# A change to a kernel

A Trainium2 kernel in Tile for eight cores. Each change is traced through the code before it is run; then its result is given, and at the end why.

## The inputs

From the reference program:

~~~python
kernel_name = 'mk_flamingo_gated_d1_seqx_r8_892359'
~~~

The reference program's inputs, by name, type and shape, before any split over the cores:

~~~text
x: bfloat16 [4, 256, 256]
ctx_512: bfloat16 [4, 256, 64]
g_xattn: bfloat16 [1]
g_ffn: bfloat16 [1]
L0_xattn_W: bfloat16 [1, 128]
L0_xattn_b: bfloat16 [1]
L0_ffn_w_router: bfloat16 [256, 32]
L0_ffn_corr_bias: bfloat16 [32]
L0_ffn_gate_w: bfloat16 [32, 256, 176]
L0_ffn_up_w: bfloat16 [32, 256, 176]
L0_ffn_down_w: bfloat16 [32, 176, 256]
L0_ffn_sh_gate_w: bfloat16 [256, 352]
L0_ffn_sh_up_w: bfloat16 [256, 352]
L0_ffn_sh_down_w: bfloat16 [352, 256]
~~~

## The kernel

This version passes the check below.

~~~python
import concourse.bass as bass
import concourse.tile as tile
from concourse import mybir
from concourse.libnrt import get_dma_mask_from_physical, logical_to_physical_core_id, PhysicalAddress
from concourse.masks import make_identity
ACT = mybir.ActivationFunctionType
ALU = mybir.AluOpType
AX = mybir.AxisListType
F32 = mybir.dt.float32
BF = mybir.dt.bfloat16
ET = mybir.EngineType
P = 128
H = 256
M = 176
NE = 32
TOK = 256
NCH = 11
BIG = 1.0e30
SPINS = (9, 2, 2, 1, 2, 1)
def input_shard_spec():
    tq = ("core_a", "core_b")
    return {
        "x": (tq, None, None),
        "ctx_512": (tq, None, None),
        "L0_ffn_gate_w": ("hbm", None, None),
        "L0_ffn_up_w": ("hbm", None, None),
        "L0_ffn_down_w": ("hbm", None, None),
        "L0_ffn_sh_gate_w": (None, "hbm"),
        "L0_ffn_sh_up_w": (None, "hbm"),
        "L0_ffn_sh_down_w": ("hbm", None),
    }
def sender_mask(arm, rank):
    base = arm.logical - arm.logical % 8
    dst = logical_to_physical_core_id(base, arm.node_id_4)
    return get_dma_mask_from_physical(logical_to_physical_core_id(base + rank, arm.node_id_4), dst)
def kernel(tc, ins, outs):
    nc = tc.nc
    out = outs[0]
    x_d = ins["x"]
    ctx_d = ins["ctx_512"]
    from contextlib import ExitStack
    with ExitStack() as es:
        cst = es.enter_context(tc.sbuf_pool(name="cst", bufs=1))
        wts = es.enter_context(tc.sbuf_pool(name="wts", bufs=1))
        act = es.enter_context(tc.sbuf_pool(name="act", bufs=1))
        wk = es.enter_context(tc.sbuf_pool(name="wk", bufs=5))
        ps = es.enter_context(tc.psum_pool(name="ps", bufs=7))
        pj = es.enter_context(tc.psum_pool(name="pj", bufs=1))
        e16 = nc.vector.snap((nc.vector.partition_id() % 2) * 16)
        f16 = nc.vector.snap(16 - e16)
        es.enter_context(tc.manual_schedule(engines={ET.PE, ET.Activation, ET.DVE, ET.Pool, ET.SP}))
        def bank(dt=F32, name="mm"):
            return ps.tile([P, 2, TOK], dt, name=name, tag="mm")
        identb = cst.tile([P, P], BF, name="identb")
        make_identity(nc, identb[:])
        x_sb = act.tile([P, 2, H], BF, name="x_sb")
        nc.sync.dma_start(out=x_sb[:], in_=x_d[0].rearrange("(t p) h -> p t h", p=P))
        ctx_sb = act.tile([P, 2, 64], BF, name="ctx_sb")
        nc.scalar.dma_start(out=ctx_sb[:], in_=ctx_d[0].rearrange("(t p) d -> p t d", p=P))
        gb = cst.tile([P, 3], BF, name="gb")
        for i, n in enumerate(("g_xattn", "g_ffn")):
            nc.gpsimd.dma_start(out=gb[:, i:i + 1], in_=ins[n][:].partition_broadcast(P))
        wcol = cst.tile([64, 2], BF, name="wcol")
        nc.sync.dma_start(out=wcol[:], in_=ins["L0_xattn_W"][:].rearrange("o (c p) -> p (o c)", p=64))
        nc.scalar.dma_start(out=gb[:, 2:3], in_=ins["L0_xattn_b"][:].partition_broadcast(P))
        cb_bias = cst.tile([P, NE], BF, name="cb_bias")
        wr = cst.tile([P, 2, NE], BF, name="wr")
        nc.gpsimd.dma_start(out=wr[:], in_=ins["L0_ffn_w_router"][:].rearrange("(p j) e -> p j e", j=2))
        nc.gpsimd.dma_start(out=cb_bias[:], in_=ins["L0_ffn_corr_bias"][:].partition_broadcast(P))
        shg = wts.tile([P, 2, M], BF, name="shg")
        nc.sync.dma_start(out=shg[:], in_=ins["L0_ffn_sh_gate_w"][:].rearrange("(p j) m -> p j m", j=2))
        shu = wts.tile([P, 2, M], BF, name="shu")
        nc.sync.dma_start(out=shu[:], in_=ins["L0_ffn_sh_up_w"][:].rearrange("(p j) m -> p j m", j=2))
        shc = wts.tile([P, 2, P], BF, name="shc")
        raw = {}
        wgt = {}
        for g in range(2):
            for nm, key in (("g", "L0_ffn_gate_w"), ("u", "L0_ffn_up_w")):
                wgt[nm, g] = wts.tile([P, 2, 8, M], BF, name=f"w{nm}{g}")
                src = ins[key][8 * g:8 * g + 8]
                if (nm, g) == ("u", 1):
                    for j in range(2):
                        nc.sync.dma_start(out=wgt[nm, g][:, j], in_=src.rearrange("e (p j) m -> j p e m", j=2)[j])
                else:
                    raw[nm, g] = wts.tile([P, 8, 2, M], BF, name=f"r{nm}{g}")
                    nc.sync.dma_start(out=raw[nm, g][:], in_=src.rearrange("e (p j) m -> p e j m", j=2))
        wd = []
        for g in range(2):
            c = wts.tile([P, NCH, H], BF, name=f"wd{g}")
            nc.sync.dma_start(out=c[:], in_=ins["L0_ffn_down_w"][8 * g:8 * g + 8].rearrange("e (q c) h -> (e q) c h", c=NCH))
            wd.append(c)
        shd = wts.tile([P, 2, H], BF, name="shd")
        nc.sync.dma_start(out=shd[:, 0, :], in_=ins["L0_ffn_sh_down_w"][0:P])
        nc.sync.dma_start(out=shd[:M - P, 1, :], in_=ins["L0_ffn_sh_down_w"][P:M])
        def reorder(copy, nm, g, j):
            copy(wgt[nm, g][:, j], raw[nm, g][:, :, j, :])
        warm = cst.tile([P, 1], F32, name="warm")
        nc.vector.memset(warm[:], 0.0)
        nc.scalar.activation(warm[:], warm[:], ACT.Silu)
        nhalf = cst.tile([P, 2], F32, name="nhalf")
        nc.vector.memset(nhalf[:], -0.5)
        onesb = cst.tile([P, TOK], BF, name="onesb")
        nc.vector.memset(onesb[:], -1.0 / 32.0)
        dyn = cst.tile([P, NE], F32, name="dyn")
        rv = [act.tile([P, 8, H], BF, name=f"rv{t}") for t in range(2)]
        recv = [r[:, 1:8, :] for r in rv]
        nc.vector.memset(recv[0], 0.0)
        nc.vector.memset(shc[:], 0.0)
        nc.vector.memset(dyn[:, bass.ds(e16, 1)], 0.0)
        nc.vector.memset(dyn[:, bass.ds(f16, 1)], 0.0)
        ident = cst.tile([P, P], F32, name="ident")
        nc.vector.tensor_copy(ident[:], identb[:])
        junk = pj.tile([P, TOK], F32, name="junk")
        def spin(n):
            for _ in range(n):
                nc.tensor.matmul(junk[:], onesb[:, 0:P], onesb[:], start=True, stop=True)
        spin(SPINS[0])
        tg = cst.tile([P, 2], F32, name="tg")
        nc.scalar.activation(tg[:], gb[:, 0:2], ACT.Tanh)
        pc = ps.tile([64, TOK], BF, name="pc", tag="mm")
        for t in range(2):
            nc.tensor.transpose(pc[:, t * P:(t + 1) * P], ctx_sb[:, t, :], identb[:])
        spin(SPINS[1])
        ctxT = act.tile([64, TOK], BF, name="ctxT")
        st1 = act.tile([P, 2, 6], F32, name="st1")
        mv1 = act.tile([P, 2, 2], F32, name="mv1")
        rs1 = act.tile([P, 2], F32, name="rs1")
        for t in range(2):
            nc.vector.bn_stats(st1[:, t, :], x_sb[:, t, :])
        for t in range(2):
            nc.vector.bn_aggr(mv1[:, t, :], st1[:, t, :])
        ve = act.tile([P, 2], F32, name="ve")
        nc.vector.tensor_scalar(ve[:, 0:1], mv1[:, 0, 1:2], 1e-5, None, ALU.add)
        nc.vector.tensor_copy(ctxT[:], pc[:])
        nc.vector.tensor_scalar(ve[:, 1:2], mv1[:, 1, 1:2], 1e-5, None, ALU.add)
        for t in range(2):
            nc.gpsimd.tensor_tensor(rs1[:, t:t + 1], ve[:, t:t + 1], nhalf[:, 0:1], ALU.pow)
        hb = cst.tile([P, 1], F32, name="hb")
        nc.vector.tensor_scalar(hb[:], gb[:, 2:3], 0.5, None, ALU.mult)
        tg4 = cst.tile([P, 1], F32, name="tg4")
        nc.vector.tensor_scalar(tg4[:], tg[:, 0:1], 0.4, None, ALU.mult)
        k03 = cst.tile([P, 1], F32, name="k03")
        nc.vector.tensor_scalar(k03[:], tg[:, 0:1], 0.3, None, ALU.mult)
        pi = ps.tile([P, 2], F32, name="pi", tag="mm")
        for t in range(2):
            nc.tensor.matmul(pi[:, t:t + 1], ctxT[:, t * P:(t + 1) * P], wcol[:, 0:1], start=True, stop=True)
        pz = ps.tile([P, TOK], F32, name="pz", tag="mm")
        nc.tensor.matmul(pz[:], wcol[:, 1:2].to_broadcast([64, P]), ctxT[:], start=True, stop=True)
        sb = act.tile([P, 2], F32, name="sb")
        s1 = act.tile([P, 2], F32, name="s1")
        y = act.tile([P, 2, H], F32, name="y")
        nc.vector.tensor_scalar(s1[:, 0:1], rs1[:, 0:1], tg4[:, 0:1], 1.0, ALU.mult, ALU.add)
        nc.vector.tensor_scalar(sb[:], pi[:], 0.5, hb[:, 0:1], ALU.mult, ALU.add)
        nc.vector.tensor_scalar(y[:, 0, :], x_sb[:, 0, :], s1[:, 0:1], None, ALU.mult)
        th = act.tile([P, 2, TOK], F32, name="th")
        sth = act.tile([P, 2], F32, name="sth")
        for t in range(2):
            nc.scalar.activation(th[:, t, :], pz[:], ACT.Tanh, bias=sb[:, t:t + 1], scale=0.5, accum_out=sth[:, t:t + 1])
        pm = ps.tile([P, NE], F32, name="pm", tag="mm")
        for j in range(2):
            nc.tensor.matmul(pm[:], onesb[:, 0:P], wr[:, j, :], start=(j == 0), stop=(j == 1))
        spin(SPINS[2])
        mx = act.tile([P, 2], F32, name="mx")
        z = act.tile([P, 2, H + 1], F32, name="z")
        nmean = act.tile([P, 2], F32, name="nmean")
        nk3 = cst.tile([P, 1], F32, name="nk3")
        nc.vector.tensor_scalar(nk3[:], tg[:, 0:1], -0.3 / H, None, ALU.mult)
        nc.vector.tensor_scalar(s1[:, 1:2], rs1[:, 1:2], tg4[:, 0:1], 1.0, ALU.mult, ALU.add)
        for t in range(2):
            nc.gpsimd.tensor_tensor(mx[:, t:t + 1], mv1[:, t, 0:1], s1[:, t:t + 1], ALU.mult)
            nc.gpsimd.tensor_scalar(nmean[:, t:t + 1], sth[:, t:t + 1], nk3[:, 0:1], mx[:, t:t + 1], ALU.mult, ALU.subtract)
            nc.gpsimd.tensor_scalar(z[:, t, H:H + 1], nmean[:, t:t + 1], -1.0, (1e-5 * H) ** 0.5, ALU.mult, ALU.add)
        nc.vector.scalar_tensor_tensor(z[:, 0, 0:H], th[:, 0, :], k03[:, 0:1], y[:, 0, :], ALU.mult, ALU.add)
        nc.vector.tensor_scalar(y[:, 1, :], x_sb[:, 1, :], s1[:, 1:2], None, ALU.mult)
        tf16 = cst.tile([P, 1], F32, name="tf16")
        nc.vector.tensor_scalar(tf16[:], tg[:, 1:2], 16.0, None, ALU.mult)
        nc.vector.scalar_tensor_tensor(z[:, 1, 0:H], th[:, 1, :], k03[:, 0:1], y[:, 1, :], ALU.mult, ALU.add)
        sq = act.tile([P, 2, H + 1], F32, name="sq")
        ssq = act.tile([P, 2], F32, name="ssq")
        ptf = [ps.tile([P, 2, P], F32, name=f"ptf{t}", tag="mm") for t in range(2)]
        for t in range(2):
            nc.scalar.activation(sq[:, t, :], z[:, t, :], ACT.Square, bias=nmean[:, t:t + 1], accum_out=ssq[:, t:t + 1])
            v = z[:, t, 0:H].rearrange("p (h j) -> p j h", j=2)
            for j in range(2):
                nc.tensor.transpose(ptf[t][:, j, :], v[:, j, :], ident[:])
            spin(SPINS[3 + t])
        wrc = cst.tile([P, 2, NE], F32, name="wrc")
        for d, o16 in ((0, e16), (16, f16)):
            nc.vector.scalar_tensor_tensor(wrc[:, :, d:d + 16], wr[:, :, bass.ds(o16, 16)], 8.0,
                                           pm[:, bass.ds(o16, 16)].unsqueeze(1).to_broadcast([P, 2, 16]), ALU.mult, ALU.add)
        rs2 = act.tile([P, 2], F32, name="rs2")
        xTf = act.tile([P, 2, 2, P], F32, name="xTf")
        for t in range(2):
            nc.gpsimd.tensor_tensor(rs2[:, t:t + 1], ssq[:, t:t + 1], nhalf[:, 0:1], ALU.pow)
            if t == 0:
                for w, o in ((shg, 0), (shu, 64)):
                    nc.gpsimd.tensor_copy(shc[:, :, o:o + M - P], w[:, :, P:M])
            (nc.vector.tensor_copy if t == 0 else nc.scalar.copy)(xTf[:, t], ptf[t][:])
        reorder(nc.gpsimd.tensor_copy, "g", 0, 0)
        def logits(t):
            for j in range(2):
                nc.tensor.matmul(pl[:, t, :], xTf[:, t, j, :], wrc[:, j, :], start=(j == 0), stop=(j == 1))
        xfb = act.tile([P, 2, H], BF, name="xfb")
        pt = [ps.tile([P, 2, P], BF, name=f"pt{t}", tag="mm") for t in range(2)]
        xT = act.tile([P, 2, TOK], BF, name="xT")
        for t in range(2):
            nc.vector.tensor_scalar(xfb[:, t, :], z[:, t, 0:H], nmean[:, t:t + 1], rs2[:, t:t + 1], ALU.add, ALU.mult)
            v = xfb[:, t, :].rearrange("p (h j) -> p j h", j=2)
            for j in range(2):
                nc.tensor.transpose(pt[t][:, j, :], v[:, j, :], identb[:])
            if t == 0:
                spin(SPINS[5])
        nc.scalar.copy(xT[:, :, 0:P], pt[0][:])
        reorder(nc.vector.tensor_copy, "g", 0, 1)
        nc.vector.tensor_copy(xT[:, :, P:TOK], pt[1][:])
        reorder(nc.vector.tensor_copy, "u", 0, 0)
        reorder(nc.vector.tensor_copy, "u", 0, 1)
        m1 = act.tile([P, 2], F32, name="m1")
        ntg = cst.tile([P, 1], F32, name="ntg")
        nc.vector.tensor_tensor(m1[:], mv1[:, :, 0], rs1[:], ALU.mult)
        nc.vector.tensor_scalar(ntg[:], tg[:, 0:1], -0.4, None, ALU.mult)
        s2 = act.tile([P, 2], F32, name="s2")
        nc.vector.tensor_scalar(s2[:], m1[:], ntg[:, 0:1], k03[:, 0:1], ALU.mult, ALU.add)
        sc = act.tile([P, 2, NE], F32, name="sc")
        nc.gpsimd.memset(recv[1], 0.0)
        cc = es.enter_context(tc.collective(replica_groups=[list(range(8))], shared_outs=[recv[0], recv[1]], sems=3))
        xhalf = act.tile([P, 2, H], F32, name="xhalf")
        for t in range(2):
            nc.gpsimd.tensor_scalar(xhalf[:, t, :], z[:, t, 0:H], s2[:, t:t + 1], 0.5, ALU.add, ALU.mult)
        hT = act.tile([P, 24, TOK], BF, name="hT")
        cb = act.tile([P, 2, TOK], BF, name="cb")
        def gw(k, j, nm):
            return wgt[nm, k // 11][:, j].rearrange("p e m -> p (e m)")[:, (k % 11)::11]
        st = {}
        def mm(q, nm):
            pp = bank(F32, "p" + nm)
            for i in range(2):
                for j in range(2):
                    nc.tensor.matmul(pp[:, i, :], gw(2 * q + i, j, nm), xT[:, j, :], start=(j == 0), stop=(j == 1))
            st[nm, q] = pp
        def silu(q):
            st["s", q] = wk.tile([P, 2, TOK], BF, name="s")
            nc.scalar.activation(st["s", q][:], st["g", q][:], ACT.Silu, scale=16.0)
        def gates(q):
            mm(q, "g")
            silu(q)
        def ups(q):
            mm(q, "u")
        def prod(q):
            u = wk.tile([P, 2, TOK], BF, name="u", bufs=8)
            nc.vector.tensor_tensor(u[:], st["u", q][:], st["s", q][:], ALU.mult)
            st["h", q] = u
        def prod_shared():
            n = M - P
            nc.vector.tensor_tensor(hT[:, 22, :], st["u", 11][:], st["s", 11][:, 0, :], ALU.mult)
            nc.vector.tensor_tensor(hT[:n, 23, :], st["g", 11][64:64 + n, 1, :], st["s", 11][:n, 1, :], ALU.mult)
        def comb_mul(q, eng):
            if q == 5:
                cbv = cb[:]
            else:
                cbv = cb[:, (2 * q) // 11:(2 * q) // 11 + 1, :].to_broadcast([P, 2, TOK])
            eng.tensor_tensor(hT[:, 2 * q:2 * q + 2, :], st["h", q][:], cbv, ALU.mult)
        cb5 = cst.tile([P, NE], F32, name="cb5")
        sfc = act.tile([P, 2, NE], F32, name="sfc")
        pr = act.tile([P, 16, 6], F32, name="pr")
        gs = act.tile([P, 16], F32, name="gs")
        g8 = act.tile([P, 2, 8], F32, name="g8")
        pen = act.tile([P, 16], F32, name="pen")
        sg = act.tile([P, 2, NE], F32, name="sg")
        msk = act.tile([P, 2, NE], F32, name="msk")
        m8 = act.tile([P, 2, 8], F32, name="m8")
        comb = act.tile([P, 2, 16], F32, name="comb")
        cl = act.tile([P, 2, 16, 16], BF, name="cl")
        def first(t):
            tt = slice(t * P, (t + 1) * P)
            for dst, w in ((pg11[:, 0, tt], shg), (pg11[:, 1, tt], shc), (pu11[:, tt], shu)):
                for j in range(2):
                    nc.tensor.matmul(dst, w[:, j, 0:P], xT[:, j, tt], start=(j == 0), stop=(j == 1))
        pg11 = bank(F32, "pg")
        pu11 = ps.tile([P, TOK], F32, name="pu11", tag="mm")
        st["g", 11], st["u", 11] = pg11, pu11
        first(0)
        first(1)
        silu(11)
        gates(0)
        pl = ps.tile([P, 2, NE], F32, name="pl", tag="mm")
        for t in range(2):
            logits(t)
            nc.scalar.activation(sc[:, t, :], pl[:, t, :], ACT.Tanh, scale=rs2[:, t:t + 1])
        prod_shared()
        ups(0)
        gates(1)
        for d, o16 in ((0, e16), (16, f16)):
            nc.vector.tensor_scalar(cb5[:, d:d + 16], cb_bias[:, bass.ds(o16, 16)], 0.5, None, ALU.add)
        nc.vector.tensor_scalar(sg[:], sc[:], 0.5, 0.5, ALU.mult, ALU.add)
        nc.vector.scalar_tensor_tensor(sfc[:], sc[:], 0.5, cb5[:].unsqueeze(1).to_broadcast([P, 2, NE]), ALU.mult, ALU.add)
        s4 = sfc[:].rearrange("p t (g k) -> p (t g) k", k=4)
        prod(0)
        nc.vector.tensor_tensor(pr[:, :, 0:3], s4[:, :, 0:3], s4[:, :, 1:4], ALU.add)
        nc.vector.tensor_tensor(pr[:, :, 3:5], s4[:, :, 0:2], s4[:, :, 2:4], ALU.add)
        nc.vector.tensor_tensor(pr[:, :, 5:6], s4[:, :, 0:1], s4[:, :, 3:4], ALU.add)
        nc.vector.tensor_reduce(gs[:], pr[:], AX.X, ALU.max)
        for t in range(2):
            nc.vector.max(g8[:, t, :], gs[:, 8 * t:8 * t + 8])
        for t in range(2):
            nc.vector.tensor_scalar(pen[:, 8 * t:8 * t + 8], gs[:, 8 * t:8 * t + 8], g8[:, t, 3:4], -BIG, ALU.is_lt, ALU.mult)
        reorder(nc.gpsimd.tensor_copy, "g", 1, 0)
        reorder(nc.gpsimd.tensor_copy, "g", 1, 1)
        ups(1)
        prod(1)
        nc.vector.tensor_tensor(msk[:].rearrange("p t (g k) -> p (t g) k", k=4), s4, pen[:].unsqueeze(2).to_broadcast([P, 16, 4]), ALU.add)
        for t in range(2):
            nc.vector.max(m8[:, t, :], msk[:, t, :])
        for t in range(2):
            nc.vector.scalar_tensor_tensor(comb[:, t, :], msk[:, t, 0:16], m8[:, t, 5:6], sg[:, t, 0:16], ALU.is_ge, ALU.mult)
        gates(2)
        ups(2)
        prod(2)
        nc.vector.tensor_copy(cl[:], comb[:].unsqueeze(3).to_broadcast([P, 2, 16, 16]))
        gates(3)
        ups(3)
        prod(3)
        gates(4)
        pcb = bank(F32, "pcb")
        for g in range(2):
            for t in range(2):
                nc.tensor.matmul(pcb[:, g, t * P:(t + 1) * P], cl[:, t, 8 * g:8 * g + 8, :].rearrange("p a b -> p (a b)"), identb[:], start=True, stop=True)
        nc.scalar.copy(cb[:], pcb[:])
        ups(4)
        prod(4)
        todo = [1, 3, 5, 7, 9]
        for q in (0, 2, 4):
            comb_mul(q, nc.gpsimd)
        for q in range(5, 11):
            gates(q)
            ups(q)
            prod(q)
            if q in (6, 8):
                comb_mul(q, nc.gpsimd)
            while todo and todo[0] < q:
                comb_mul(todo.pop(0), nc.vector)
                if q < 10:
                    break
        comb_mul(10, nc.vector)
        ORDER = [22, 23] + list(range(22))
        part = [r[:, 0, :] for r in rv]
        def down(t, c0, c1):
            acc = ps.tile([P, c1 - c0], F32, name=f"acc{t}_{c0}", tag="mm")
            for i, k in enumerate(ORDER):
                if k < 22:
                    lhsT, rhs = hT[:, k, t * P:(t + 1) * P], wd[k // 11][:, k % 11, c0:c1]
                else:
                    n = P if k == 22 else M - P
                    lhsT, rhs = hT[:n, k, t * P:(t + 1) * P], shd[:n, k - 22, c0:c1]
                nc.tensor.matmul(acc[:], lhsT, rhs, start=(i == 0), stop=(i == 23))
            nc.vector.scalar_tensor_tensor(part[t][:, c0:c1], acc[:], tf16[:, 0:1], xhalf[:, t, c0:c1], ALU.mult, ALU.add)
        def exchange(first, pieces):
            for arm in tc.SwitchCoreId([ET.Pool], n=256):
                rank = arm.logical % 8
                if rank == 0 and first == 0:
                    cc.wait_entry_barrier(synchronizes=[])
                for i, (t, c0, c1) in enumerate(pieces, first):
                    if rank != 0:
                        dst_phys = logical_to_physical_core_id(arm.logical - rank, arm.node_id_4)
                        dpa = PhysicalAddress.from_phys(dst_phys, node_id=arm.node_id_4)
                        cc.remote_dma(rv[t][:, rank, c0:c1], part[t][:, c0:c1], remote_sem=cc.sems[i], pid=dpa.pnc,
                                      routing_id=dpa.rid, dma_engine_mask=sender_mask(arm, rank))
                    else:
                        tot = sum(bin(sender_mask(arm, r)).count("1") for r in range(1, 8))
                        cc.wait_inc(cc.sems[i], tot, acquire=[rv[t][:, 1:8, c0:c1]])
        o = [act.tile([P, 4, H], BF, name=f"o{t}") for t in range(2)]
        def finish(t, c0, c1):
            nc.vector.tensor_tensor(o[t][:, :, c0:c1], rv[t][:, 0:8:2, c0:c1], rv[t][:, 1:8:2, c0:c1], ALU.add)
        def store(t, c0, c1):
            with tc.If(pid_sp == 0):
                nc.sync.dma_start(out=out[:, t * P:(t + 1) * P, c0:c1].rearrange("b p h -> p b h"), in_=o[t][:, :, c0:c1])
        C = 176
        pid_sp = nc.sync.partition_id()
        down(0, 0, H)
        exchange(0, [(0, 0, H)])
        finish(0, 0, H)
        store(0, 0, H)
        down(1, 0, C)
        down(1, C, H)
        exchange(1, [(1, 0, C), (1, C, H)])
        finish(1, 0, C)
        finish(1, C, H)
        store(1, 0, H)
~~~

## The check

Each version is built for the chip and then run in the instruction-level simulator with its race detector on. The run must end, and the outputs must be finite and agree with the reference within bounds. A version can fail by a data race, a semaphore race, a deadlock, NaN or inf, wrong values, a read of memory that it has not written, or a refusal by the build. The simulator fills memory that was never written with NaN and refuses most reads of bytes that still belong to an earlier tile. Tile gives a tile its slot at its first write; tiles of one tag take their slots in the order in which the code first writes them, while other ready work may be reordered; a deadlock over slots is found when the kernel is built.

## Change 1, to the kernel above

~~~diff
--- before.py
+++ after.py
@@ -16,7 +16,7 @@
 TOK = 256
 NCH = 11
 BIG = 1.0e30
-SPINS = (9, 2, 2, 1, 2, 1)
+SPINS = (9, 2, 5, 1, 2, 3)
 def input_shard_spec():
     tq = ("core_a", "core_b")
     return {
@@ -72,6 +72,8 @@
         shu = wts.tile([P, 2, M], BF, name="shu")
         nc.sync.dma_start(out=shu[:], in_=ins["L0_ffn_sh_up_w"][:].rearrange("(p j) m -> p j m", j=2))
         shc = wts.tile([P, 2, P], BF, name="shc")
+        shd = wts.tile([P, 2, H], BF, name="shd")
+        nc.gpsimd.memset(shd[:, 1, :], 0.0)
         raw = {}
         wgt = {}
         for g in range(2):
@@ -104,7 +106,7 @@
         dyn = cst.tile([P, NE], F32, name="dyn")
         rv = [act.tile([P, 8, H], BF, name=f"rv{t}") for t in range(2)]
         recv = [r[:, 1:8, :] for r in rv]
-        nc.vector.memset(recv[0], 0.0)
+        nc.vector.memset(recv[0][:, :, 0:2], 0.0)
         nc.vector.memset(shc[:], 0.0)
         nc.vector.memset(dyn[:, bass.ds(e16, 1)], 0.0)
         nc.vector.memset(dyn[:, bass.ds(f16, 1)], 0.0)
@@ -125,16 +127,15 @@
         st1 = act.tile([P, 2, 6], F32, name="st1")
         mv1 = act.tile([P, 2, 2], F32, name="mv1")
         rs1 = act.tile([P, 2], F32, name="rs1")
-        for t in range(2):
+        ve = act.tile([P, 2], F32, name="ve")
+        def var(t):
             nc.vector.bn_stats(st1[:, t, :], x_sb[:, t, :])
-        for t in range(2):
             nc.vector.bn_aggr(mv1[:, t, :], st1[:, t, :])
-        ve = act.tile([P, 2], F32, name="ve")
-        nc.vector.tensor_scalar(ve[:, 0:1], mv1[:, 0, 1:2], 1e-5, None, ALU.add)
+            nc.vector.tensor_scalar(ve[:, t:t + 1], mv1[:, t, 1:2], 1e-5, None, ALU.add)
+            nc.gpsimd.tensor_tensor(rs1[:, t:t + 1], ve[:, t:t + 1], nhalf[:, 0:1], ALU.pow)
+        var(0)
         nc.vector.tensor_copy(ctxT[:], pc[:])
-        nc.vector.tensor_scalar(ve[:, 1:2], mv1[:, 1, 1:2], 1e-5, None, ALU.add)
-        for t in range(2):
-            nc.gpsimd.tensor_tensor(rs1[:, t:t + 1], ve[:, t:t + 1], nhalf[:, 0:1], ALU.pow)
+        var(1)
         hb = cst.tile([P, 1], F32, name="hb")
         nc.vector.tensor_scalar(hb[:], gb[:, 2:3], 0.5, None, ALU.mult)
         tg4 = cst.tile([P, 1], F32, name="tg4")
@@ -149,8 +150,8 @@
         sb = act.tile([P, 2], F32, name="sb")
         s1 = act.tile([P, 2], F32, name="s1")
         y = act.tile([P, 2, H], F32, name="y")
+        nc.vector.tensor_scalar(sb[:], pi[:], 0.5, hb[:, 0:1], ALU.mult, ALU.add)
         nc.vector.tensor_scalar(s1[:, 0:1], rs1[:, 0:1], tg4[:, 0:1], 1.0, ALU.mult, ALU.add)
-        nc.vector.tensor_scalar(sb[:], pi[:], 0.5, hb[:, 0:1], ALU.mult, ALU.add)
         nc.vector.tensor_scalar(y[:, 0, :], x_sb[:, 0, :], s1[:, 0:1], None, ALU.mult)
         th = act.tile([P, 2, TOK], F32, name="th")
         sth = act.tile([P, 2], F32, name="sth")
@@ -170,6 +171,8 @@
             nc.gpsimd.tensor_tensor(mx[:, t:t + 1], mv1[:, t, 0:1], s1[:, t:t + 1], ALU.mult)
             nc.gpsimd.tensor_scalar(nmean[:, t:t + 1], sth[:, t:t + 1], nk3[:, 0:1], mx[:, t:t + 1], ALU.mult, ALU.subtract)
             nc.gpsimd.tensor_scalar(z[:, t, H:H + 1], nmean[:, t:t + 1], -1.0, (1e-5 * H) ** 0.5, ALU.mult, ALU.add)
+        for w, o in ((shg, 0), (shu, 64)):
+            nc.vector.tensor_copy(shc[:, :, o:o + M - P], w[:, :, P:M])
         nc.vector.scalar_tensor_tensor(z[:, 0, 0:H], th[:, 0, :], k03[:, 0:1], y[:, 0, :], ALU.mult, ALU.add)
         nc.vector.tensor_scalar(y[:, 1, :], x_sb[:, 1, :], s1[:, 1:2], None, ALU.mult)
         tf16 = cst.tile([P, 1], F32, name="tf16")
@@ -192,9 +195,6 @@
         xTf = act.tile([P, 2, 2, P], F32, name="xTf")
         for t in range(2):
             nc.gpsimd.tensor_tensor(rs2[:, t:t + 1], ssq[:, t:t + 1], nhalf[:, 0:1], ALU.pow)
-            if t == 0:
-                for w, o in ((shg, 0), (shu, 64)):
-                    nc.gpsimd.tensor_copy(shc[:, :, o:o + M - P], w[:, :, P:M])
             (nc.vector.tensor_copy if t == 0 else nc.scalar.copy)(xTf[:, t], ptf[t][:])
         reorder(nc.gpsimd.tensor_copy, "g", 0, 0)
         def logits(t):
@@ -222,12 +222,13 @@
         s2 = act.tile([P, 2], F32, name="s2")
         nc.vector.tensor_scalar(s2[:], m1[:], ntg[:, 0:1], k03[:, 0:1], ALU.mult, ALU.add)
         sc = act.tile([P, 2, NE], F32, name="sc")
-        nc.gpsimd.memset(recv[1], 0.0)
+        nc.gpsimd.memset(recv[1][:, :, 0:2], 0.0)
         cc = es.enter_context(tc.collective(replica_groups=[list(range(8))], shared_outs=[recv[0], recv[1]], sems=3))
         xhalf = act.tile([P, 2, H], F32, name="xhalf")
         for t in range(2):
             nc.gpsimd.tensor_scalar(xhalf[:, t, :], z[:, t, 0:H], s2[:, t:t + 1], 0.5, ALU.add, ALU.mult)
         hT = act.tile([P, 24, TOK], BF, name="hT")
+        nc.gpsimd.memset(hT[:, 23, :], 0.0)
         cb = act.tile([P, 2, TOK], BF, name="cb")
         def gw(k, j, nm):
             return wgt[nm, k // 11][:, j].rearrange("p e m -> p (e m)")[:, (k % 11)::11]
@@ -286,6 +287,7 @@
         pl = ps.tile([P, 2, NE], F32, name="pl", tag="mm")
         for t in range(2):
             logits(t)
+        for t in range(2):
             nc.scalar.activation(sc[:, t, :], pl[:, t, :], ACT.Tanh, scale=rs2[:, t:t + 1])
         prod_shared()
         ups(0)
@@ -350,8 +352,7 @@
                 if k < 22:
                     lhsT, rhs = hT[:, k, t * P:(t + 1) * P], wd[k // 11][:, k % 11, c0:c1]
                 else:
-                    n = P if k == 22 else M - P
-                    lhsT, rhs = hT[:n, k, t * P:(t + 1) * P], shd[:n, k - 22, c0:c1]
+                    lhsT, rhs = hT[:, k, t * P:(t + 1) * P], shd[:, k - 22, c0:c1]
                 nc.tensor.matmul(acc[:], lhsT, rhs, start=(i == 0), stop=(i == 23))
             nc.vector.scalar_tensor_tensor(part[t][:, c0:c1], acc[:], tf16[:, 0:1], xhalf[:, t, c0:c1], ALU.mult, ALU.add)
         def exchange(first, pieces):
~~~

### Trace

1. The hunks in order:
 - `SPINS` entries 2 and 5 grow from 2 to 5 and from 1 to 3: more matmuls into `junk`.
 - `shd = wts.tile(...)` plus a Pool memset of `shd[:, 1, :]` is inserted after `shc`, in pool `wts`, bufs=1.
 - The memset of `recv[0]` shrinks to columns 0:2.
 - `var(t)` groups bn_stats, bn_aggr, the eps add and the Pool pow per t.
 - `sb` moves ahead of `s1[:, 0:1]`.
 - The two `shc` copies move from Pool to DVE, ahead of `z`.
 - The memset of `recv[1]` shrinks to columns 0:2.
 - A Pool memset of `hT[:, 23, :]` is added.
 - The `logits` and Tanh loops are split.
 - `down` now uses 128 rows for k=23 in both `hT` and `shd`.

2. Spins. `spin(n)` writes `junk[:]` from `onesb`, with start and stop both True. Pool `pj` has one buffer, 256 fp32 per partition is 1 KiB of one bank, and no printed line reads it. Three more calls after `pm` and two more between the `pt` transposes only lengthen the PE queue. That adds no wait on another engine.

3. `var`. For t=0: bn_stats writes `st1[:,0,:]`, bn_aggr writes `mv1[:,0,:]`, the add writes `ve[:,0:1]`, and Pool writes `rs1[:,0:1]` from `ve` and `nhalf`. `nhalf` is memset earlier by DVE. Then `ctxT` is copied and t=1 repeats at column 1. All operands are SBUF on Pool. The later reader `s1[:, 0:1]` reads `rs1[:, 0:1]`, already written in trace order, and Tile places the semaphores.

4. `sb` before `s1`. Does DVE stall in a cycle? `sb` reads `pi`, whose matmuls need `ctxT` (an earlier DVE copy) and `wcol` (a DMA). `hb` is written above. PE needs no later DVE work to reach `pi`, since the spins and `pc` transposes come earlier and need only older data. No cycle forms. `sb` has one PSUM tensor input.

5. `shc` on DVE. `nc.vector.memset(shc[:], 0.0)` precedes in program order. The copies fill columns 0:48 from `shg[:, :, 128:176]` and 64:112 from `shu`. Both sources have full DMAs. The reader is `first(t)`, which uses `w[:, j, 0:P]`, traced later. The only wait gained is on those DMAs, which wait on no compute. Pool loses the two copies, and nothing else was ordered by them.

6. `hT` memset. It covers 128 rows of chunk 23, traced before `prod_shared`. That line then writes `hT[:n, 23, :]` with n = 48, so rows 48 to 127 remain 0. The write-after-write between Pool and DVE is tracked by Tile. `comb_mul` writes chunks 2q and 2q+1 for q up to 10, that is 0 to 21, and never touches 23. So the lhsT side is fully written.

7. Split logits. `pl` is [128, 2, 32] fp32, 256 bytes, one bank. The group for t=0 runs j=0 start and j=1 stop; then t=1 starts. The Trainium skill's PSUM page says a first matmul clears the written-bits of the whole bank over the quadrants it writes, not the data. Group 0 is finished by then, so its sums stay. The two Tanh reads follow. `xTf` and `rs2` for both t are produced earlier, so PE waits on nothing new that depends on ACT's Tanh.

8. `shd`. Does the early memset reach the bytes `down` reads? The diff inserts the allocation after `shc`, and no hunk removes the original lines after the `wd` loop. The hunk offsets confirm it: +2 at the `rv` hunk (`-104` to `+106`), with no deletion between. So the code after the change still executes, after `wd`:
`shd = wts.tile([P, 2, H], BF, name="shd")`,
then DMAs into `shd[:, 0, :]` and `shd[:M - P, 1, :]`.
The Python name is rebound. There are two tiles: A (memset on plane 1) and B (DMA).

9. What B has written: plane 0, rows 0 to 127, from `[0:P]`; plane 1, rows 0 to 47, from `[P:M]`. Rows 48 to 127 of plane 1 (256 bf16, 512 bytes each) have no writer under B. `down` closes over the final binding, B.

10. Run `down(0, 0, 256)`. i=0, k=22: `hT[:, 22, 0:128]` and `shd[:, 0, 0:256]`, written. i=1, k=23: `shd[:, 1, 0:256]`, 128 partitions, of which 80 were not written in B. Previously `shd[:n, ...]` with n = 48 stopped at the written rows.

11. Could A's zeros serve? Both tiles have the same name in a pool with bufs=1, so they share one slot. B takes it at its first write, after A's memset is released. The remaining 80 rows then still belong to the earlier tile A, and a read of them is refused. If the tiles instead had separate slots, the rows would be never-written memory holding NaN. Neither reading closes it.

12. Does sharing the slot hang first? Pool's memset of A stands after plain DMA issues and depends on nothing later; the SP DMA into B waits for it. No cycle. Reuse of a name is already common, as with `bank` tiles, so no refusal follows from that.

13. `recv` memsets. `finish(t, c0, c1)` is executed by every core and reads `rv[t][:, 1:8:2, c0:c1]` and slots 2, 4, 6. On rank 0 the remote writes and `wait_inc(... acquire=...)` cover them. On ranks 1 to 7 nothing prints a write to slots 1 to 7 beyond columns 0:2, so columns 2 to 255 are unwritten when DVE reads them. The store is skipped there, but the read is made. How the collective marks `shared_outs` is not printed, so this is a second suspicion, and it comes after `down(0)`.

14. Weighing: the unwritten rows of the second `shd` are read on every core and every schedule, at the second matmul of `down(0)`, ahead of any `finish`. The forecast is a read of memory that was never written for that tile or still holds the earlier tile's data. NaN is the nearest alternative, if the simulator lets the read through.

Verdict before the run: it reads memory that it has not written, or goes out of bounds (chance of passing: 4 in 100).

### Result

The version read memory that it had not written, or went out of bounds.

~~~text
concourse.bass_interp.WorkerFailure: Worker process crashed during simulation: 1 (exit code 1), 2 (exit code 1), 3 (exit code 1), 4 (exit code 1), 5 (exit code 1), 6 (exit code 1), 7 (exit code 1), 8 (exit code 1)
Worker 1 raised RuntimeError: Attempt to read data for sbuf tensor shd_158 (id: 26) accessed memory that's potentially conflicting with
- shd_140 (line 75, id: 16)
(The other workers' errors are in this exception's `raised`, and on stderr.)
~~~

## Trying a fix

Steps 8 to 11 found this. The reader named, `shd_158`, is the tile bound after the `wd` loop; `shd_140` (line 75) is the inserted, zeroed one. The repair needs one tile carrying both zeros and rows, so the second allocation goes.

~~~diff
--- before.py
+++ after.py
@@ -92,5 +92,4 @@
             nc.sync.dma_start(out=c[:], in_=ins["L0_ffn_down_w"][8 * g:8 * g + 8].rearrange("e (q c) h -> (e q) c h", c=NCH))
             wd.append(c)
-        shd = wts.tile([P, 2, H], BF, name="shd")
         nc.sync.dma_start(out=shd[:, 0, :], in_=ins["L0_ffn_sh_down_w"][0:P])
         nc.sync.dma_start(out=shd[:M - P, 1, :], in_=ins["L0_ffn_sh_down_w"][P:M])
~~~

Both DMAs now fill the zeroed tile; the one into rows 0 to 47 of plane 1 waits for the Pool memset. Rows 48 to 127 stay zero, as in `hT[:, 23, :]`, so the extra products are zero. The remaining risk is `finish` on ranks 1 to 7, which reads columns of `rv` beyond 0:2 that nothing wrote. No earlier tile appears to hold those bytes, and the NaN sums are never stored, so passing is likely. Chance of passing: 85 in 100.

The patched version read memory that it had not written, or went out of bounds.

~~~text
concourse.bass_interp.WorkerFailure: Worker process crashed during simulation: 5 (exit code 1)
Worker 5 raised RuntimeError: Attempt to read data for sbuf tensor rv0_168 (id: 30) accessed memory that's partially uninitialized
~~~

### A second try, on top of the first

The `shd` conflict is gone, and a fault it hid now shows; the first forecast wrongly took this read as harmless. The message names `rv0`, which `finish(0, 0, H)` reads on every core. Only rank 0 receives the peers' pieces and has the `wait_inc`; worker 5 is likely a sender. A sender writes `part[0]`, slot 0, in full, but in slots 1 to 7 only columns 0:2, from the shrunken memset. So of 1024 elements per partition, the even-slot operand has 256 + 3 × 2 = 262 written and the odd-slot operand 4 × 2 = 8. The change's cut from `recv[0]` to columns 0:2 set it off; `recv[1]` has the same slip. Every column that `finish` reads needs a writer on the senders. Full memsets supply that before the collective opens, without putting `finish` under a branch.

~~~diff
--- before.py
+++ after.py
@@ -106,5 +106,5 @@
         rv = [act.tile([P, 8, H], BF, name=f"rv{t}") for t in range(2)]
         recv = [r[:, 1:8, :] for r in rv]
-        nc.vector.memset(recv[0][:, :, 0:2], 0.0)
+        nc.vector.memset(recv[0], 0.0)
         nc.vector.memset(shc[:], 0.0)
         nc.vector.memset(dyn[:, bass.ds(e16, 1)], 0.0)
@@ -222,5 +222,5 @@
         nc.vector.tensor_scalar(s2[:], m1[:], ntg[:, 0:1], k03[:, 0:1], ALU.mult, ALU.add)
         sc = act.tile([P, 2, NE], F32, name="sc")
-        nc.gpsimd.memset(recv[1][:, :, 0:2], 0.0)
+        nc.gpsimd.memset(recv[1], 0.0)
         cc = es.enter_context(tc.collective(replica_groups=[list(range(8))], shared_outs=[recv[0], recv[1]], sems=3))
         xhalf = act.tile([P, 2, H], F32, name="xhalf")
~~~

Slots 1 to 7 of both `rv` tiles are written in full on every core, so both operands of `finish` are initialised for both values of t. The memsets stand where the passing version had them, before `tc.collective`, so no new race with remote writes is expected. No tile grows. What remains is the rest of the change, such as the zeroed row padding, the DVE copies and the split Tanh loop, all of which trace clean. Chance of passing: 93 in 100.

The patched version passed the check.

The run confirms that one `shd` tile and full `recv` memsets, applied together, pass; it was not run on a chip. The patch cures both faults and gives up the two shrunken memsets, keeping the rest of the change. The `recv[1]` hunk was not tested alone. Try 1 calls `shd_158` "The reader named"; it is the tile being read, and the message names no instruction as reader.

## Why change 1 failed

The rule for `shd` comes from the message and the check's text: most reads of bytes that still belong to an earlier tile are refused. The passing kernel was protected by `shd[:n, ...]`, which stopped at the 48 written rows.

The second rule is the check's refusal of a read of memory that was never written, and it holds even where the result goes unused. `finish` runs on every core, while the arrivals and `wait_inc` exist on rank 0 alone. On ranks 1 to 7 the full memsets were the protection; the `tc.If` guards `store`, not the read.

On a chip (not run), by the code, both faults would leave the stored output alone. The zeroing of `shd` plane 1 finishes before the second tile takes the slot, so rows 48 to 127 hold zeros and meet zeros in `hT[:, 23, :]`. The senders' sums in `o` are never stored.

The trace in hindsight. The forecast was right about the outcome. Steps 8 to 11 decided the first fault: two bindings, 48 written rows, 80 rows left, one shared slot.

The first result settles step 11's alternative: the tiles overlap, so separate slots with NaN drop out. It also bears out step 12, since the build finished and simulation began.

The run of the first patch bears out step 13's second suspicion. Declaring `shared_outs` did not make the columns count as written, and the simulator refused the read instead of letting NaN pass into `o`. The first try saw the same risk and weighed it too lightly because the sums are not stored.

To carry over. When a change moves a tile's allocation up to zero its padding, check that the old allocation of that name is gone; otherwise the padding is written in one tile and read in another. When it shrinks a memset, check the read on every core, also where the result is discarded.
